# A change to a kernel

A Trainium2 kernel in raw Bass. Each change is traced through the code before it is run; then its result is given, and at the end why.

## The inputs

The reference program's inputs, by name, type and shape:

~~~text
x: float32 [32, 128, 256]
ctx_1024: float32 [32, 128, 256]
g_xattn: float32 [1]
g_ffn: float32 [1]
L0_xattn_wq_w: float32 [256, 256]
L0_xattn_wq_b: float32 [256]
L0_xattn_wk_w: float32 [256, 256]
L0_xattn_wk_b: float32 [256]
L0_xattn_wv_w: float32 [256, 256]
L0_xattn_wv_b: float32 [256]
L0_xattn_dense_w: float32 [256, 256]
L0_xattn_dense_b: float32 [256]
L0_ffn_router_w: float32 [256, 14]
L0_ffn_w1: float32 [14, 256, 512]
L0_ffn_b1: float32 [14, 512]
L0_ffn_w2: float32 [14, 512, 256]
L0_ffn_b2: float32 [14, 256]
~~~

## The kernel

This version passes the check below. Parts that the changes do not touch are left out, as marked.

~~~python
from contextlib import ExitStack
import numpy as np
import concourse.bass as bass
from concourse import mybir
P = 128
B = 32
D = 256
DC = D // P
H = 16
DH = D // H
HQ = 4
QUADS = H // HQ
RT = 32
HT = RT // DH
VB = 32
HG = H // DC
E = 14
F = 512
FC = F // P
TOK = B * P
REGION = TOK + P
SLOTS = (TOK - E) // P + E
R = 5
IDLE_ROWS = (SLOTS - TOK // P) * P
ROW = 2 * D
NEG = -1.0e9
EPS = 1e-5
NO_TOKEN = TOK
NAMES = E * REGION + IDLE_ROWS
LOGIT = D
RANK = LOGIT + 16
HEAD_OF = [ch * HG + HT * q + v for q in range(QUADS) for ch in range(DC) for v in range(HT)]
B1_AT = DC * F
B2_AT = B1_AT + FC
UPW = B2_AT + D
# ... lines 36 to 39 left out
ALU = mybir.AluOpType
ACT = mybir.ActivationFunctionType
AX_X = mybir.AxisListType.X
CONST_COLS = {}
# ... lines 44 to 66 left out
    def __init__(self, i, k):
        self.i, self.k = i, k
        self.n = i * 4 + k
        self.slot = k % 4
        self.par = k % 2
        self.round = i + k // 4
        self.static = isinstance(i, int)
    def ok(self, last=B - 1):
        return not self.static or 0 <= self.n <= last
    def back(self, k):
        return Batch(self.i, self.k - k)
def wait(eng, sem, value):
    if isinstance(value, int) and value <= 0:
        return
    eng.wait_ge(sem, value)
def run_steps(eng, step, deepest=9):
    first = -(-deepest // 4)
    for t in range(4 * first):
        step(Batch(0, t))
    with eng.Fori(first, B // 4) as i:
        for j in range(4):
            step(Batch(i, j))
    for t in range(B, B + deepest):
        step(Batch(B // 4, t - B))
def flamingo_kernel(nc, x, ctxt, gates, wq, wk, wv, wd, bqk, bv, bd, rw, w1b, w2, consts, out):
    token_rows = nc.dram_tensor("token_rows", [TOK + P, ROW], F32, kind="Internal").ap()
    token_names = nc.dram_tensor("token_names", [NAMES, 2], I32, kind="Internal").ap()
    x_view = x.rearrange("b s d -> s b d")
    out_rows = out.rearrange("b s d -> (b s) d")
    with ExitStack() as ctx:
        def sb(name, shape, dt=F32):
            return ctx.enter_context(nc.sbuf_tensor(name, shape, dt))
        def sem(name):
            return ctx.enter_context(nc.semaphore(name))
        w_ring = sb("w_ring", [P, R, UPW])
        W2 = sb("W2", [P, E, FC, D])
        C = sb("C", [P, consts.shape[1]])
        def const(name):
            a, b = CONST_COLS[name]
            return C[:, a:b]
        ident = const("ident")
        later_bf = sb("later_bf", [P, HQ, RT], BF16)
        rows_of_bf = sb("rows_of_bf", [P, P // RT, P], BF16)
        before_bf = sb("before_bf", [P, P], BF16)
        ones_bf = sb("ones_bf", [P, P], BF16)
        rows = sb("rows", [P, 4, ROW])
        gate_raw = sb("gate_raw", [P, 2])
        gate = sb("gate", [P, 2])
        half = sb("half", [P, 1])
        logits = sb("logits", [P, 4, E])
        onehot = sb("onehot", [P, 2, E], BF16)
        pair_seen = sb("pair_seen", [P, E], BF16)
        seen = sb("seen", [P, E], BF16)
# ... lines 120 to 134 left out
        stats2 = sb("stats2", [P, 4, 6])
        moments2 = sb("moments2", [P, 4, 2])
        rstd2 = sb("rstd2", [P, 4, 2])
# ... lines 138 to 140 left out
        ARENA = 16000
        arena = sb("arena", [P, ARENA])
        taken = [0]
        def part(n):
            taken[0] += n
            assert taken[0] <= ARENA, taken
            return arena[:, taken[0] - n:taken[0]]
        wq_sb = part(DC * D).rearrange("p (c n) -> p c n", c=DC)
        wk_sb = part(DC * D).rearrange("p (c n) -> p c n", c=DC)
        wv_sb = part(DC * D).rearrange("p (c n) -> p c n", c=DC)
        wd_sb = part(DC * D).rearrange("p (c n) -> p c n", c=DC)
        rw_sb = part(DC * E).rearrange("p (c n) -> p c n", c=DC)
        bqk_sb = part(2 * DC)
        bv_sb = part(DC)
        resid_bias = part(D)
# ... lines 156 to 161 left out
        k_t = part(D).rearrange("p (c s) -> p c s", c=DC)
        k_masked = part(2 * DC * HT * P).rearrange("p (r c v s) -> p r c v s", r=2, c=DC, v=HT)
# ... lines 164 to 169 left out
        bd_rep = attn_t
        bv_rep = x_biased[:, 3, :].rearrange("p (c s) -> p c s", c=DC)
# ... lines 172 to 192 left out
        bank = [ctx.enter_context(nc.psum_tensor(f"bank{k}", [P, 512], F32)) for k in range(8)]
        hid_bank = [bank[k] for k in (0, 1, 2, 6, 7)]
        small_loaded = sem("small_loaded")
        consts_loaded = sem("consts_loaded")
        attn_w_loaded = sem("attn_w_loaded")
        experts_loaded = sem("experts_loaded")
        x_loaded = [sem(f"x_loaded{r}") for r in range(4)]
        c_loaded = [sem(f"c_loaded{r}") for r in range(4)]
        idle_written = sem("idle_written")
        setup_pool = sem("setup_pool")
        tanh_done = sem("tanh_done")
        consts_cast = sem("consts_cast")
        bv_spread = sem("bv_spread")
        out_bias_done = sem("out_bias_done")
        resid_bias_ready = sem("resid_bias_ready")
# ... lines 208 to 215 left out
        k_masked_ready = sem("k_masked_ready")
# ... lines 217 to 219 left out
        rstd2_ready = sem("rstd2_ready")
        scores_ready = sem("scores_ready")
# ... lines 222 to 224 left out
        k_ready = sem("k_ready")
# ... lines 226 to 231 left out
        wd_scaled = sem("wd_scaled")
# ... lines 233 to 240 left out
        stats2_done = sem("stats2_done")
        moments2_ready = sem("moments2_ready")
        rstd2_step = sem("rstd2_step")
        h_ready = sem("h_ready")
# ... lines 245 to 249 left out
        seen_ready = sem("seen_ready")
# ... lines 251 to 255 left out
        pool_waits = sem("pool_waits")
        vector_waits = sem("vector_waits")
        counts_done = sem("counts_done")
        table_step = sem("table_step")
# ... lines 260 to 266 left out
        base_ready = sem("base_ready")
# ... lines 268 to 272 left out
        block = ctx.enter_context(nc.Block())
        @block.sync
        def _(sp):
            sp.dma_start(C[:, :], consts).then_inc(consts_loaded, 16)
            def hold(sem_, value):
                wait(sp, sem_, value)
                if not isinstance(value, int):
                    sp.sem_inc(load_waits, 1)
            def load(b):
                hold(x_used, b.n - 3)
                hold(xn_ready, b.n - 3)
                sp.dma_start(x_in[:, b.slot, :], x_view[:, bass.ds(b.n, 1), :]
                             .rearrange("s b d -> s (b d)")).then_inc(x_loaded[b.slot], 16)
                hold(v_done, b.n - 3)
                sp.dma_start(c_in[:, b.slot, :, :].rearrange("p c s -> p (c s)"),
                             ctxt[:, bass.ds(b.n, 1), :].rearrange("p b n -> p (b n)")
                             ).then_inc(c_loaded[b.slot], 16)
            def store(b):
                hold(h_ready, b.n + 1)
                sp.dma_start(token_rows[bass.ds(b.n * P, P), :], rows[:, b.slot, :]).then_inc(row_stored[b.slot], 16)
            def step(t):
                if t.ok():
                    load(t)
                b = t.back(6)
                if b.ok():
                    store(b)
                if t.static and t.n == 0:
                    for dst, src in ((wq_sb, wq), (wk_sb, wk), (wv_sb, wv), (wd_sb, wd), (rw_sb, rw)):
                        sp.dma_start(dst, src).then_inc(attn_w_loaded, 16)
            run_steps(sp, step)
            for r in range(4):
                hold(name_stored[r], 16 * (B // 4) + 16)
            hold(tables_ready, 1)
            def load_names(r, s):
                row = sp.value_load(slot_rows[0:1, bass.ds(s, 1)], min_val=0, max_val=NAMES - P)
                sp.dma_start(slot_names[:, bass.ds(s, 1), :].rearrange("p s o -> p (s o)"), token_names[bass.ds(row, P), :]
                             ).then_inc(names_loaded[r], 16)
            def load_up(r, s):
                ex = sp.value_load(slot_expert[0:1, bass.ds(s, 1)], min_val=0, max_val=E - 1)
                sp.dma_start(w_ring[:, r, :], w1b[bass.ds(ex, 1), :, :].rearrange("e p n -> (e p) n")
                             ).then_inc(up_loaded[r], 16)
            for k in range(R):
                load_names(k, k)
                load_up(k, k)
            with sp.Fori(1, SLOTS // R) as i:
                for k in range(R):
                    hold(names_loaded[k], i * 16)
                    load_names(k, i * R + k)
                    hold(hid_t_ready, i * R + (k - R + 1))
                    hold(base_ready, i * R + (k - R + 1))
                    load_up(k, i * R + k)
        @block.gpsimd
        def _(pool):
            done = [0]
            def link(ins):
                done[0] += 1
                ins.then_inc(setup_pool, 1)
                pool.wait_ge(setup_pool, done[0])
            pool.memset(half[:, :], -0.5)
            pool.memset(values, 0.0)
            pool.memset(seen[:, :], 0.0)
            pool.memset(ones_bf[:, :], 1.0)
            link(pool.memset(rows[:, 3, :], 0.0))
            pool.dma_start(token_rows[TOK:TOK + P, :], rows[:, 3, :]).then_inc(idle_written, 16)
            no_names = k_masked.rearrange("p r c v s -> p (r c v s)").bitcast(I32)[:, 0:NAMES // P * 2]
            link(pool.memset(no_names, NO_TOKEN))
            blank = token_names.rearrange("(p n) o -> p (n o)", p=P)
            for r in range(4):
                n = slice(r * NAMES // P // 2, (r + 1) * NAMES // P // 2)
                pool.dma_start(blank[:, n], no_names[:, n]).then_inc(name_stored[r], 16)
            pool.wait_ge(idle_written, 16)
            for r in range(4):
                pool.wait_ge(name_stored[r], 16)
            pool.wait_ge(consts_loaded, 16)
            pool.wait_ge(resid_bias_ready, 1)
            def hold(sem_, value):
                wait(pool, sem_, value)
                if not isinstance(value, int):
                    pool.sem_inc(pool_waits, 1)
            def inverse_std(b, var, rs, counter, done_):
                pool.tensor_scalar(rs[:, b.slot, 0:1], var, EPS, None, ALU.add).then_inc(counter, 1)
                hold(counter, b.n + 1)
                pool.tensor_tensor(rs[:, b.slot, 1:2], rs[:, b.slot, 0:1], half[:, :], ALU.pow).then_inc(done_, 1)
            def step(t):
                a1, a2, c, h, g = t.back(1), t.back(2), t.back(4), t.back(5), t.back(9)
                if c.ok():
                    hold(rinv_ready, c.n + 1)
                    hold(mixed_done, t.n - 4)
                    for gr in range(DC):
                        ins = pool.tensor_copy(
                            rinv_rep[:, gr * P:(gr + 1) * P].rearrange("p (j e w) -> p j e w", j=HQ, e=HT),
                            rinv[:, gr * HG:(gr + 1) * HG].rearrange("p (e j o) -> p j e o", j=HQ, o=1)
                            .to_broadcast([P, HQ, HT, DH]))
                    ins.then_inc(rinv_rep_ready, 1)
                if h.ok():
                    hold(moments2_ready, h.n + 1)
                    inverse_std(h, moments2[:, h.slot, 1:2], rstd2, rstd2_step, rstd2_ready)
                if a1.ok():
                    hold(moments_ready, a1.n + 1)
                    inverse_std(a1, moments[:, a1.slot, 1:2], rstd, rstd_step, rstd_ready)
                if a2.ok():
                    hold(x_loaded[a2.slot], (a2.round + 1) * 16)
                    hold(x2_ready, a2.n - 3)
                    pool.tensor_tensor(x_biased[:, a2.slot, :], x_in[:, a2.slot, :], resid_bias,
                                       ALU.add).then_inc(x_used, 1)
                    hold(k_ready, a2.n + 1)
                    hold(scores_ready, a2.n - 1)
                    for ch in range(DC):
                        ins = pool.tensor_tensor(
                            k_masked[:, a2.par, ch, :, :],
                            k_t[:, ch, :].rearrange("p (o s) -> p o s", o=1).to_broadcast([P, HT, P]),
                            const("headmask").rearrange("p (v o) -> p v o", o=1).to_broadcast([P, HT, P]),
                            ALU.mult)
                    ins.then_inc(k_masked_ready, 1)
                if g.ok() and g.par == 1:
                    for b in (g.back(1), g):
                        hold(name_stored[b.slot], b.round * 16 + 16)
                        pool.tensor_copy(name[:, b.slot, 0:1],
                                         const("token")[:, bass.ds(b.n, 1)]).then_inc(token_written, 1)
                    hold(token_written, g.n + 1)
                    hold(pos_ready, g.n + 1)
                    hold(weight_ready, g.n + 1)
                    for b in (g.back(1), g):
                        pool.indirect_dma_start(
                            out=token_names, out_offset=bass.IndirectOffsetOnAxis(ap=pos[:, b.slot:b.slot + 1], axis=0),
                            in_=name[:, b.slot, :], in_offset=None).then_inc(name_stored[b.slot], 16)
            run_steps(pool, step)
            for r in range(4):
                hold(row_stored[r], 16 * (B // 4))
            hold(tables_ready, 1)
            def fetch(r, s, rnd):
                hold(names_loaded[r], rnd * 16 + 16)
                pool.tensor_copy(fetch_idx[:, r:r + 1], slot_names[:, bass.ds(s, 1), 0]).then_inc(fetch_named, 1)
                hold(fetch_named, s + 1)
                pool.indirect_dma_start(
                    out=g_rows[:, r, :], out_offset=None, in_=token_rows,
                    in_offset=bass.IndirectOffsetOnAxis(ap=fetch_idx[:, r:r + 1], axis=0)
                ).then_inc(rows_fetched[r], 16)
            def store(r, s):
                hold(idx_ready, s + 1)
                hold(out_ready, s + 1)
                pool.indirect_dma_start(
                    out=out_rows, out_offset=bass.IndirectOffsetOnAxis(ap=g_name[:, r, 0:1], axis=0),
                    in_=g_out[:, r, :], in_offset=None, bounds_check=TOK - 1, oob_is_err=False
                ).then_inc(out_stored[r], 16)
            for k in range(R):
                fetch(k, k, 0)
            with pool.Fori(0, SLOTS // R - 1) as i:
                for k in range(R):
                    store(k, i * R + k)
                    fetch(k, i * R + (k + R), i + 1)
            for k in range(R):
                store(k, SLOTS - R + k)
            for k in range(R):
                pool.wait_ge(out_stored[k], 16 * (SLOTS // R))
        @block.scalar
        def _(act):
            act.dma_start(gate_raw[:, :], gates.to_broadcast([P, 2])).then_inc(small_loaded, 16)
            act.dma_start(bqk_sb, bqk).then_inc(small_loaded, 16)
            act.dma_start(bv_sb, bv).then_inc(small_loaded, 16)
            act.dma_start(bd_rep, bd.to_broadcast([P, D])).then_inc(small_loaded, 16)
            act.wait_ge(small_loaded, 64)
            act.activation(gate[:, :], gate_raw[:, :], ACT.Tanh).then_inc(tanh_done, 1)
            for e in range(E):
                act.dma_start(W2[:, e, :, :].rearrange("p c n -> p (c n)"), w2[e]).then_inc(experts_loaded, 16)
            def step(t):
                a, b, d, e = t.back(2), t.back(3), t.back(6), t.back(7)
                def exponentials(q):
                    act.wait_ge(max_ready, b.n * 4 + (q + 1))
                    wait(act, probs_transposed, b.n * 4 + (q - 3))
                    for v in range(HQ):
                        h = q * HQ + v
                        ins = act.activation(probs[:, q, v, :], bank[q][:, v * P:(v + 1) * P], ACT.Exp,
                                             bias=negmax[:, b.par, h:h + 1], accum_out=rsum[:, b.par, h:h + 1])
                    ins.then_inc(probs_ready, 1)
                def transposed_probs(q):
                    act.wait_ge(probs_transposed, b.n * 4 + (q + 1))
                    wait(act, av_done, b.n)
                    act.activation(probs_t[:, q, :, :].rearrange("p v s -> p (v s)"),
                                   bank[4 + q % 2][:, :], ACT.Copy).then_inc(probs_t_scalar, 1)
                if a.ok() or d.ok():
                    lo, hi = (0 if a.ok() else DC), (4 if d.ok() else DC)
                    act.wait_ge(xh_transposed, t.n - 1)
                    wait(act, mixed_done, t.n - 4)
                    if a.ok():
                        wait(act, qk_done, a.n - 1)
                    act.activation(xh_t[:, t.par, lo:hi, :].rearrange("p c s -> p (c s)"),
                                   bank[6][:, lo * P:hi * P], ACT.Copy).then_inc(xh_ready, 1)
                if b.ok():
                    for q in range(3):
                        exponentials(q)
                if a.ok():
                    act.wait_ge(q_ready, a.n + 1)
                    wait(act, k_masked_ready, a.n)
                    for ch in range(DC):
                        ins = act.activation(k_t[:, ch, :], bank[6][:, (DC + ch) * P:(DC + ch + 1) * P],
                                             ACT.Identity, bias=bqk_sb[:, DC + ch:DC + ch + 1])
                    ins.then_inc(k_ready, 1)
                if b.ok():
                    exponentials(3)
                if a.ok():
                    act.wait_ge(v_done, a.n + 1)
                    wait(act, av_done, a.n - 3)
                    for e_ in range(HT):
                        ins = act.activation(values[:, a.slot, e_, :, e_ * DH:(e_ + 1) * DH],
                                             bank[0][:, e_ * P:(e_ + 1) * P].rearrange("p (h w) -> p h w", h=HG),
                                             ACT.Copy)
                    ins.then_inc(v_raw_ready, 1)
                if e.ok() and e.par == 1:
                    act.wait_ge(shifted_ready, e.n + 1)
                    act.activation(exp_logits[:, :, :], shifted[:, :, :], ACT.Exp).then_inc(exp_logits_ready, 2)
                if b.ok():
                    transposed_probs(2)
                    transposed_probs(3)
            run_steps(act, step)
            def gelu(k, s, rnd):
                act.wait_ge(up_loaded[k], rnd * 16 + 16)
                act.wait_ge(hid_done, s + 1)
                for ch in range(FC):
                    ins = act.activation(hid_t[:, k, ch, :], hid_bank[k][:, ch * P:(ch + 1) * P], ACT.Gelu,
                                         bias=w_ring[:, k, B1_AT + ch:B1_AT + ch + 1])
                ins.then_inc(hid_t_ready, 1)
            with act.Fori(0, SLOTS // R) as i:
                for k in range(R):
                    gelu(k, i * R + k, i)
        @block.vector
        def _(dve):
            dve.wait_ge(consts_loaded, 16)
            dve.tensor_copy(rows_of_bf[:, :, :].rearrange("p g q -> p (g q)"), const("rows_of"))
            dve.tensor_copy(later_bf[:, :, :], const("later").rearrange("p (o k) -> p o k", o=1)
                            .to_broadcast([P, HQ, RT]))
            dve.tensor_copy(before_bf[:, :], const("before")).then_inc(consts_cast, 1)
            dve.wait_ge(small_loaded, 64)
            dve.tensor_copy(bv_rep, bv_sb.rearrange("p (c o) -> p c o", o=1).to_broadcast([P, DC, P])
                            ).then_inc(bv_spread, 1)
            dve.wait_ge(out_bias_done, 1)
            dve.tensor_tensor(resid_bias, bank[7][:, 0:D], bd_rep, ALU.add).then_inc(bv_spread, 1)
            dve.wait_ge(bv_spread, 2)
            dve.wait_ge(tanh_done, 1)
            dve.tensor_scalar(resid_bias, resid_bias, gate[:, 0:1], None, ALU.mult).then_inc(resid_bias_ready, 1)
            dve.tensor_scalar(wd_sb, wd_sb, gate[:, 0:1], None, ALU.mult).then_inc(wd_scaled, 1)
            def step(t):
                a, a1, a2, b, c, h, e, f = t, t.back(1), t.back(2), t.back(3), t.back(4), t.back(5), t.back(7), t.back(8)
                def maxima(q):
                    dve.wait_ge(scores_ready, b.n + 1)
                    dve.tensor_reduce(negmax[:, b.par, q * HQ:(q + 1) * HQ],
                                      bank[q][:, :].rearrange("p (v k) -> p v k", v=HQ),
                                      axis=AX_X, op=ALU.max, negate=True).then_inc(max_ready, 1)
                def transposed_probs(q):
                    dve.wait_ge(probs_transposed, b.n * 4 + (q + 1))
                    wait(dve, av_done, b.n)
                    dve.tensor_copy(probs_t[:, q, :, :].rearrange("p v s -> p (v s)"),
                                    bank[4 + q % 2][:, :]).then_inc(probs_t_vector, 1)
                def normed(n, dst, src, mom, rs, ready, signal):
                    dve.wait_ge(ready, n.n + 1)
                    dve.tensor_scalar(dst, src, mom[:, n.slot, 0:1], rs[:, n.slot, 1:2],
                                      ALU.subtract, ALU.mult).then_inc(signal, 1)
                if b.ok():
                    maxima(0)
# ... lines 532 to 534 left out
                if b.ok():
                    for q in range(1, QUADS):
                        maxima(q)
                mixed = c.ok() or e.ok() or (f.ok() and f.par == 1)
                if mixed:
                    dve.wait_ge(mixed_done, t.n - 3)
                if c.ok():
                    ins = dve.tensor_copy(rinv_t, bank[5][:, 0:D])
                    ins.then_inc(rinv_t_ready, 1)
                if a.ok():
                    dve.wait_ge(stats_done, a.n + 1)
                    dve.sem_inc(vector_waits, 1)
                    dve.bn_aggr(moments[:, a.slot, :], stats[:, a.slot, :]).then_inc(moments_ready, 1)
                if c.ok():
                    dve.wait_ge(rinv_t_ready, c.n + 1)
                    dve.wait_ge(av_done, c.n + 1)
                    wait(dve, dense_done, c.n)
                    dve.tensor_tensor(attn_t, bank[7][:, 0:D], rinv_t, ALU.mult).then_inc(attn_ready, 1)
                if mixed:
                    if e.ok():
# ... lines 555 to 565 left out
                if a2.ok():
                    dve.wait_ge(qk_done, a2.n + 1)
                    wait(dve, scores_ready, a2.n - 1)
                    for ch in range(DC):
# ... lines 570 to 572 left out
                if e.ok() and e.par == 1:
# ... lines 574 to 582 left out
                    dve.tensor_tensor(route_order[:, :, :], route_eq[:, :, :],
                                      const("first").rearrange("p (o e) -> p o e", o=1).to_broadcast([P, 2, E]),
                                      ALU.mult).then_inc(route_step, 1)
                    dve.wait_ge(route_step, base + 3)
                    dve.tensor_reduce(route_pick[:, :], route_order[:, :, :], axis=AX_X,
# ... lines 588 to 592 left out
                if c.ok():
# ... lines 594 to 596 left out
                    dve.tensor_tensor(rows[:, c.slot, D:2 * D], bank[7][:, D:2 * D], x_biased[:, c.slot, :],
                                      ALU.add).then_inc(x2_ready, 1)
                if b.ok():
                    transposed_probs(0)
                    transposed_probs(1)
                if a1.ok():
                    wait(dve, xh_transposed, a1.n - 1)
                    normed(a1, xn[:, a1.par, :], x_in[:, a1.slot, :], moments, rstd, rstd_ready, xn_ready)
                if c.ok():
                    dve.wait_ge(x2_ready, c.n + 1)
                    dve.bn_stats(stats2[:, c.slot, :], rows[:, c.slot, D:2 * D]).then_inc(stats2_done, 1)
                if b.ok():
                    dve.wait_ge(probs_ready, b.n * 4 + 4)
                    wait(dve, rinv_rep_ready, b.n)
                    dve.reciprocal(rinv[:, :], rsum[:, b.par, :]).then_inc(rinv_ready, 1)
                if h.ok():
                    normed(h, rows[:, h.slot, 0:D], rows[:, h.slot, D:2 * D], moments2, rstd2, rstd2_ready, h_ready)
                if f.ok() and f.par == 1:
                    base = (f.n - 1) * 4
                    dve.wait_ge(exp_logits_ready, f.n + 1)
                    dve.tensor_reduce(exp_sum[:, :], exp_logits[:, :, :], axis=AX_X,
                                      op=ALU.add).then_inc(route_step, 1)
                    dve.tensor_tensor(pair_seen[:, :], onehot[:, 0, :], onehot[:, 1, :],
                                      ALU.add).then_inc(route_step, 1)
                    dve.wait_ge(mixed_ready, t.n - 3)
                    dve.tensor_tensor(rank_at[:, :, :], rank_at[:, :, :], onehot[:, :, :],
                                      ALU.mult).then_inc(route_step, 1)
                    dve.wait_ge(route_step, base + 5)
                    dve.reciprocal(exp_inv[:, :], exp_sum[:, :]).then_inc(route_step, 1)
                    dve.wait_ge(route_step, base + 6)
                    dve.tensor_tensor(seen[:, :], seen[:, :], pair_seen[:, :], ALU.add).then_inc(seen_ready, 2)
                    dve.wait_ge(route_step, base + 7)
                    dve.tensor_reduce(pos_f[:, :], rank_at[:, :, :], axis=AX_X,
                                      op=ALU.add).then_inc(pos_summed, 2)
                    dve.wait_ge(route_step, base + 8)
                    for n in (f.back(1), f):
                        wait(dve, name_stored[n.slot], n.round * 16 + 16)
                    dve.tensor_scalar(name[:, f.slot - 1:f.slot + 1, 1].bitcast(F32),
                                      exp_inv[:, :], gate[:, 1:2], None, ALU.mult).then_inc(weight_ready, 2)
                    dve.wait_ge(pos_summed, f.n + 1)
                    dve.tensor_copy(pos[:, f.slot - 1:f.slot + 1], pos_f[:, :]).then_inc(pos_ready, 2)
                if c.ok():
                    dve.wait_ge(stats2_done, c.n + 1)
                    dve.sem_inc(vector_waits, 1)
                    dve.bn_aggr(moments2[:, c.slot, :], stats2[:, c.slot, :]).then_inc(moments2_ready, 1)
            run_steps(dve, step)
            done = [0]
            def link(ins):
                done[0] += 1
                ins.then_inc(table_step, 1)
                dve.wait_ge(table_step, done[0])
            def over_e(ap, n):
                return ap.rearrange("p (s o) -> p s o", o=1).to_broadcast([P, n, E])
            def over_s(ap):
                return ap.rearrange("p (o e) -> p o e", o=1).to_broadcast([P, SLOTS, E])
            dve.wait_ge(counts_done, 1)
            dve.memset(t_one, 1.0)
            link(dve.tensor_copy(t_cnt, bank[7][:, 0:E]))
# ... lines 655 to 659 left out
            link(dve.tensor_tensor(t_a, over_s(t_cum), over_e(const("slot"), SLOTS), ALU.is_le))
# ... lines 661 to 663 left out
            link(dve.tensor_tensor(t_c, const("slot"), t_c, ALU.subtract))
# ... lines 665 to 670 left out
            def up(r, s):
                dve.wait_ge(gx_transposed, s + 1)
                dve.tensor_copy(g_xt[:, r, :, :].rearrange("p c s -> p (c s)"), bank[3][:, 0:D]).then_inc(gx_ready, 1)
            def base(r, s, rnd):
                wait(dve, out_stored[r], rnd * 16)
                dve.tensor_copy(g_name[:, r, :], slot_names[:, bass.ds(s, 1), :].rearrange("p s o -> p (s o)")
                                ).then_inc(idx_ready, 1)
                dve.wait_ge(up_loaded[r], rnd * 16 + 16)
                dve.wait_ge(idx_ready, s + 1)
                dve.scalar_tensor_tensor(g_base[:, r, :], w_ring[:, r, B2_AT:B2_AT + D], g_name[:, r, 1:2].bitcast(F32),
                                         g_rows[:, r, D:2 * D], ALU.mult, ALU.add).then_inc(base_ready, 1)
            def result(r, s):
                dve.wait_ge(base_ready, s + 1)
                dve.wait_ge(y_done, s + 1)
                dve.scalar_tensor_tensor(g_out[:, r, :], bank[5][:, 0:D], g_name[:, r, 1:2].bitcast(F32),
                                         g_base[:, r, :], ALU.mult, ALU.add).then_inc(out_ready, 1)
            def slot(k, s, rnd, ahead=True):
                base(k, s, rnd)
                if ahead:
                    up((k + 2) % R, s + 2)
                result(k, s)
# ... lines 692 to 699 left out
                slot(k, SLOTS - R + k, SLOTS // R - 1, ahead=k + 2 < R)
        @block.tensor
        def _(pe):
            pe.wait_ge(attn_w_loaded, 16 * 5)
            pe.wait_ge(bv_spread, 1)
            for ch in range(DC):
                ins = pe.matmul(bank[7][:, 0:D], bv_rep[:, ch, :], wd_sb[:, ch, :], start=(ch == 0), stop=(ch == DC - 1))
            ins.then_inc(out_bias_done, 1)
            pe.wait_ge(resid_bias_ready, 1)
            pe.wait_ge(consts_cast, 1)
            pe.wait_ge(wd_scaled, 1)
            def step(t):
                a, b, c, d, e, f = (t.back(k) for k in (2, 3, 4, 6, 7, 8))
                def scores():
                    for g in range(P // RT):
                        for q in range(QUADS):
                            rt = slice(RT * q, RT * q + RT)
                            pe.matmul(bank[q][:, :].rearrange("p (v k) -> p v k", v=HQ)[:, :, g * RT:(g + 1) * RT],
                                      rows_of_bf[rt, g, :], later_bf[rt, :, :], start=(g == 0), stop=False)
                    for ch in range(DC):
                        for q in range(QUADS):
                            rt = slice(RT * q, RT * q + RT)
                            ins = pe.matmul(bank[q][:, ch * HT * P:(ch + 1) * HT * P], q_t[rt, b.par, ch, :],
                                            k_masked[rt, b.par, ch, :, :].rearrange("p v k -> p (v k)"),
                                            start=False, stop=(ch == DC - 1))
                    ins.then_inc(scores_ready, 1)
                def transpose_probs(q):
                    pe.wait_ge(probs_ready, b.n * 4 + (q + 1))
                    for v in range(HQ):
                        ins = pe.transpose(bank[4 + q % 2][:, v * P:(v + 1) * P], probs[:, q, v, :], ident)
                    ins.then_inc(probs_transposed, 1)
                def attend():
                    for q in range(QUADS):
                        g, e_ = q // HT, q % HT
                        for j in range(HQ):
                            ins = pe.matmul(bank[7][VB * j:VB * (j + 1), g * P:(g + 1) * P],
                                            values[:, c.slot, e_, g * HQ + j, :], probs_t[:, q, j, :],
                                            start=(e_ == 0), stop=(e_ == 1))
                    ins.then_inc(av_done, 1)
                if b.ok():
                    pe.wait_ge(q_ready, b.n + 1)
                    pe.wait_ge(k_masked_ready, b.n + 1)
                    pe.wait_ge(v_raw_ready, b.n + 1)
                    scores()
                if a.ok():
                    pe.wait_ge(xn_ready, a.n + 1)
                    for ch in range(DC):
                        ins = pe.transpose(bank[6][:, ch * P:(ch + 1) * P], xn[:, a.par, ch * P:(ch + 1) * P], ident)
                if d.ok():
                    pe.wait_ge(h_ready, d.n + 1)
                    if not a.ok():
                        pe.wait_ge(xh_ready, t.n - 2)
# ... lines 752 to 773 left out
                if f.ok() and f.par == 1:
                    pe.wait_ge(onehot_ready, f.n + 1)
                    wait(pe, seen_ready, f.n - 1)
                    if not b.ok():
                        pe.wait_ge(mixed_ready, t.n - 4)
# ... lines 779 to 785 left out
                if c.ok() or e.ok() or (f.ok() and f.par == 1):
                    ins.then_inc(mixed_done, 1)
                if a.ok():
                    pe.wait_ge(xh_ready, t.n - 1)
                    pe.wait_ge(c_loaded[a.slot], (a.round + 1) * 16)
                    for k, w in ((0, wq_sb), (1, wk_sb)):
                        for half_ in range(DC):
# ... lines 793 to 796 left out
                                                start=(ch == 0), stop=(ch == DC - 1))
                    ins.then_inc(qk_done, 1)
                if c.ok():
                    pe.wait_ge(attn_ready, c.n + 1)
                    for ch in range(DC):
                        ins = pe.matmul(bank[7][:, D:2 * D], attn_t[:, ch * P:(ch + 1) * P], wd_sb[:, ch, :],
                                        start=(ch == 0), stop=(ch == DC - 1))
# ... lines 804 to 807 left out
                        pe.wait_ge(mixed_ready, t.n - 3)
                    transpose_probs(1)
                if a.ok():
                    for ch in range(DC):
                        ins = pe.matmul(bank[0][:, 0:D], c_in[:, a.slot, ch, :], wv_sb[:, ch, :],
                                        start=(ch == 0), stop=(ch == DC - 1))
                    ins.then_inc(v_done, 1)
                if b.ok():
                    for q in (2, 3):
                        pe.wait_ge(probs_t_vector, b.n * 2 + (q - 1))
                        transpose_probs(q)
            run_steps(pe, step)
            pe.wait_ge(seen_ready, B)
            pe.matmul(bank[7][:, 0:E], ones_bf[:, :], seen[:, :], start=True, stop=True).then_inc(counts_done, 1)
            pe.wait_ge(tables_ready, 1)
            pe.wait_ge(experts_loaded, 16 * E)
            def up_in(r, s, rnd):
                pe.wait_ge(rows_fetched[r], rnd * 16 + 16)
                if not (isinstance(s, int) and s == 0):
                    pe.wait_ge(gx_ready, s)
                for ch in range(DC):
                    ins = pe.transpose(bank[3][:, ch * P:(ch + 1) * P], g_rows[:, r, ch * P:(ch + 1) * P], ident)
                ins.then_inc(gx_transposed, 1)
            def expert(s):
                return pe.value_load(slot_expert[0:1, bass.ds(s, 1)], min_val=0, max_val=E - 1)
            def up(r, s, rnd):
                pe.wait_ge(up_loaded[r], rnd * 16 + 16)
                pe.wait_ge(gx_ready, s + 1)
                for f in range(FC):
                    for ch in range(DC):
                        at = ch * F + f * P
                        ins = pe.matmul(hid_bank[r][:, f * P:(f + 1) * P], w_ring[:, r, at:at + P], g_xt[:, r, ch, :],
                                        start=(ch == 0), stop=(ch == DC - 1))
                ins.then_inc(hid_done, 1)
            def down(r, s):
                ex = expert(s)
                pe.wait_ge(hid_t_ready, s + 1)
                if not (isinstance(s, int) and s == 0):
                    pe.wait_ge(out_ready, s)
                for ch in range(FC):
                    ins = pe.matmul(bank[5][:, 0:D], hid_t[:, r, ch, :],
                                    W2[:, bass.ds(ex, 1), ch, :].rearrange("p e n -> p (e n)"),
                                    start=(ch == 0), stop=(ch == FC - 1))
                ins.then_inc(y_done, 1)
            def slot(k, s, rnd, left=R):
                if left > 2:
                    up_in((k + 2) % R, s + 2, rnd + (k + 2) // R)
                if left > 1:
                    up((k + 1) % R, s + 1, rnd + (k + 1) // R)
                down(k, s)
# ... lines 858 to 867 left out
def kernel(x, ctx_1024, g_xattn, g_ffn, L0_xattn_wq_w, L0_xattn_wq_b, L0_xattn_wk_w, L0_xattn_wk_b,
# ... lines 869 to 872 left out
    def in_chunks(w):
        return np.asarray(w).reshape(-1, P, w.shape[-1]).transpose(1, 0, 2)
    def column(v):
        return np.asarray(v).reshape(-1, P).T
    def dims(slots):
        return np.concatenate([np.arange(HEAD_OF[q * HQ + j] * DH, (HEAD_OF[q * HQ + j] + 1) * DH) for q, j in slots])
# ... lines 879 to 901 left out
    aps = [nc.dram_tensor(name, a.shape, mybir.dt.from_np(a.dtype), kind="ExternalInput").ap()
           for name, a in arrays.items()]
    out = nc.dram_tensor("out", (B, P, D), F32, kind="ExternalOutput").ap()
# ... lines 905 to 908 left out
~~~

## The check

Each version is built for the chip and then run in the instruction-level simulator with its race detector on. The run must end, and the outputs must be finite and agree with the reference within bounds. A version can fail by a data race, a semaphore race, a deadlock, NaN or inf, wrong values, a read of memory that it has not written, or a refusal by the build. The simulator fills memory that was never written with NaN and refuses most reads of bytes that still belong to an earlier tile. The race detector takes semaphore waits and drains, with what follows from them, as order. Queue order serves between TensorE's matmuls and transposes, except in the row-tile case below; on another engine it does not order a compute instruction's write after an earlier compute instruction's read, whatever the distance. It also counts as data races, when nothing orders them, two engines on one PSUM bank and 32-partition quadrant, reads included; two matmuls from different row tiles of one tiling mode into one bank and quadrant; and two Pool instructions in which different Q7 cores both read or both write the same 16 partitions, the cores being counted from each operand's start partition. A wait on an engine's compute instruction covers its earlier compute instructions. Most reads of SBUF or PSUM bytes last written under another tensor's name are refused, padding included.

## Change 1, to the kernel above

~~~diff
--- before.py
+++ after.py
@@ -194,7 +194,9 @@
         hid_bank = [bank[k] for k in (0, 1, 2, 6, 7)]
         small_loaded = sem("small_loaded")
         consts_loaded = sem("consts_loaded")
-        attn_w_loaded = sem("attn_w_loaded")
+        qk_w_loaded = sem("qk_w_loaded")
+        v_w_loaded = sem("v_w_loaded")
+        out_w_loaded = sem("out_w_loaded")
         experts_loaded = sem("experts_loaded")
         x_loaded = [sem(f"x_loaded{r}") for r in range(4)]
         c_loaded = [sem(f"c_loaded{r}") for r in range(4)]
@@ -273,7 +275,6 @@
         block = ctx.enter_context(nc.Block())
         @block.sync
         def _(sp):
-            sp.dma_start(C[:, :], consts).then_inc(consts_loaded, 16)
             def hold(sem_, value):
                 wait(sp, sem_, value)
                 if not isinstance(value, int):
@@ -293,12 +294,17 @@
             def step(t):
                 if t.ok():
                     load(t)
-                b = t.back(6)
+                if t.static and t.n == 0:
+                    sp.dma_start(C[:, :], consts).then_inc(consts_loaded, 16)
+                    for dst, src, loaded in ((wk_sb, wk, qk_w_loaded), (wq_sb, wq, qk_w_loaded), (wv_sb, wv, v_w_loaded),
+                                             (wd_sb, wd, out_w_loaded), (rw_sb, rw, out_w_loaded)):
+                        sp.dma_start(dst, src).then_inc(loaded, 16)
+                b = t.back(7)
                 if b.ok():
                     store(b)
-                if t.static and t.n == 0:
-                    for dst, src in ((wq_sb, wq), (wk_sb, wk), (wv_sb, wv), (wd_sb, wd), (rw_sb, rw)):
-                        sp.dma_start(dst, src).then_inc(attn_w_loaded, 16)
+                if t.static and 5 <= t.n < 12:
+                    for e in (2 * (t.n - 5), 2 * (t.n - 5) + 1):
+                        sp.dma_start(W2[:, e, :, :].rearrange("p c n -> p (c n)"), w2[e]).then_inc(experts_loaded, 16)
             run_steps(sp, step)
             for r in range(4):
                 hold(name_stored[r], 16 * (B // 4) + 16)
@@ -340,11 +346,6 @@
             for r in range(4):
                 n = slice(r * NAMES // P // 2, (r + 1) * NAMES // P // 2)
                 pool.dma_start(blank[:, n], no_names[:, n]).then_inc(name_stored[r], 16)
-            pool.wait_ge(idle_written, 16)
-            for r in range(4):
-                pool.wait_ge(name_stored[r], 16)
-            pool.wait_ge(consts_loaded, 16)
-            pool.wait_ge(resid_bias_ready, 1)
             def hold(sem_, value):
                 wait(pool, sem_, value)
                 if not isinstance(value, int):
@@ -353,6 +354,16 @@
                 pool.tensor_scalar(rs[:, b.slot, 0:1], var, EPS, None, ALU.add).then_inc(counter, 1)
                 hold(counter, b.n + 1)
                 pool.tensor_tensor(rs[:, b.slot, 1:2], rs[:, b.slot, 0:1], half[:, :], ALU.pow).then_inc(done_, 1)
+            def mask_keys(n):
+                hold(k_ready, n.n + 1)
+                hold(scores_ready, n.n - 1)
+                for ch in range(DC):
+                    ins = pool.tensor_tensor(
+                        k_masked[:, n.par, ch, :, :],
+                        k_t[:, ch, :].rearrange("p (o s) -> p o s", o=1).to_broadcast([P, HT, P]),
+                        const("headmask").rearrange("p (v o) -> p v o", o=1).to_broadcast([P, HT, P]),
+                        ALU.mult)
+                ins.then_inc(k_masked_ready, 1)
             def step(t):
                 a1, a2, c, h, g = t.back(1), t.back(2), t.back(4), t.back(5), t.back(9)
                 if c.ok():
@@ -370,20 +381,21 @@
                 if a1.ok():
                     hold(moments_ready, a1.n + 1)
                     inverse_std(a1, moments[:, a1.slot, 1:2], rstd, rstd_step, rstd_ready)
+                first = a2.static and a2.n == 0
+                if first:
+                    pool.wait_ge(idle_written, 16)
+                    for r in range(4):
+                        pool.wait_ge(name_stored[r], 16)
+                    pool.wait_ge(consts_loaded, 16)
+                    mask_keys(a2)
+                    pool.wait_ge(resid_bias_ready, 1)
                 if a2.ok():
                     hold(x_loaded[a2.slot], (a2.round + 1) * 16)
                     hold(x2_ready, a2.n - 3)
                     pool.tensor_tensor(x_biased[:, a2.slot, :], x_in[:, a2.slot, :], resid_bias,
                                        ALU.add).then_inc(x_used, 1)
-                    hold(k_ready, a2.n + 1)
-                    hold(scores_ready, a2.n - 1)
-                    for ch in range(DC):
-                        ins = pool.tensor_tensor(
-                            k_masked[:, a2.par, ch, :, :],
-                            k_t[:, ch, :].rearrange("p (o s) -> p o s", o=1).to_broadcast([P, HT, P]),
-                            const("headmask").rearrange("p (v o) -> p v o", o=1).to_broadcast([P, HT, P]),
-                            ALU.mult)
-                    ins.then_inc(k_masked_ready, 1)
+                    if not first:
+                        mask_keys(a2)
                 if g.ok() and g.par == 1:
                     for b in (g.back(1), g):
                         hold(name_stored[b.slot], b.round * 16 + 16)
@@ -419,8 +431,9 @@
                 fetch(k, k, 0)
             with pool.Fori(0, SLOTS // R - 1) as i:
                 for k in range(R):
+                    hold(base_ready, i * R + (k + 1))
+                    fetch(k, i * R + (k + R), i + 1)
                     store(k, i * R + k)
-                    fetch(k, i * R + (k + R), i + 1)
             for k in range(R):
                 store(k, SLOTS - R + k)
             for k in range(R):
@@ -433,8 +446,6 @@
             act.dma_start(bd_rep, bd.to_broadcast([P, D])).then_inc(small_loaded, 16)
             act.wait_ge(small_loaded, 64)
             act.activation(gate[:, :], gate_raw[:, :], ACT.Tanh).then_inc(tanh_done, 1)
-            for e in range(E):
-                act.dma_start(W2[:, e, :, :].rearrange("p c n -> p (c n)"), w2[e]).then_inc(experts_loaded, 16)
             def step(t):
                 a, b, d, e = t.back(2), t.back(3), t.back(6), t.back(7)
                 def exponentials(q):
@@ -497,20 +508,22 @@
                     gelu(k, i * R + k, i)
         @block.vector
         def _(dve):
-            dve.wait_ge(consts_loaded, 16)
-            dve.tensor_copy(rows_of_bf[:, :, :].rearrange("p g q -> p (g q)"), const("rows_of"))
-            dve.tensor_copy(later_bf[:, :, :], const("later").rearrange("p (o k) -> p o k", o=1)
-                            .to_broadcast([P, HQ, RT]))
-            dve.tensor_copy(before_bf[:, :], const("before")).then_inc(consts_cast, 1)
-            dve.wait_ge(small_loaded, 64)
-            dve.tensor_copy(bv_rep, bv_sb.rearrange("p (c o) -> p c o", o=1).to_broadcast([P, DC, P])
-                            ).then_inc(bv_spread, 1)
-            dve.wait_ge(out_bias_done, 1)
-            dve.tensor_tensor(resid_bias, bank[7][:, 0:D], bd_rep, ALU.add).then_inc(bv_spread, 1)
-            dve.wait_ge(bv_spread, 2)
-            dve.wait_ge(tanh_done, 1)
-            dve.tensor_scalar(resid_bias, resid_bias, gate[:, 0:1], None, ALU.mult).then_inc(resid_bias_ready, 1)
-            dve.tensor_scalar(wd_sb, wd_sb, gate[:, 0:1], None, ALU.mult).then_inc(wd_scaled, 1)
+            def cast_constants():
+                dve.wait_ge(consts_loaded, 16)
+                dve.tensor_copy(rows_of_bf[:, :, :].rearrange("p g q -> p (g q)"), const("rows_of"))
+                dve.tensor_copy(later_bf[:, :, :], const("later").rearrange("p (o k) -> p o k", o=1)
+                                .to_broadcast([P, HQ, RT]))
+                dve.tensor_copy(before_bf[:, :], const("before")).then_inc(consts_cast, 1)
+                dve.wait_ge(small_loaded, 64)
+                dve.tensor_copy(bv_rep, bv_sb.rearrange("p (c o) -> p c o", o=1).to_broadcast([P, DC, P])
+                                ).then_inc(bv_spread, 1)
+            def fold_gate():
+                dve.wait_ge(out_bias_done, 1)
+                dve.tensor_tensor(resid_bias, bank[7][:, 0:D], bd_rep, ALU.add).then_inc(bv_spread, 1)
+                dve.wait_ge(bv_spread, 2)
+                dve.wait_ge(tanh_done, 1)
+                dve.tensor_scalar(resid_bias, resid_bias, gate[:, 0:1], None, ALU.mult).then_inc(resid_bias_ready, 1)
+                dve.tensor_scalar(wd_sb, wd_sb, gate[:, 0:1], None, ALU.mult).then_inc(wd_scaled, 1)
             def step(t):
                 a, a1, a2, b, c, h, e, f = t, t.back(1), t.back(2), t.back(3), t.back(4), t.back(5), t.back(7), t.back(8)
                 def maxima(q):
@@ -535,6 +548,9 @@
                 if b.ok():
                     for q in range(1, QUADS):
                         maxima(q)
+                last = c.static and c.n == B - 1
+                if h.static and h.n == B - 1:
+                    normed(h, rows[:, h.slot, 0:D], rows[:, h.slot, D:2 * D], moments2, rstd2, rstd2_ready, h_ready)
                 mixed = c.ok() or e.ok() or (f.ok() and f.par == 1)
                 if mixed:
                     dve.wait_ge(mixed_done, t.n - 3)
@@ -602,14 +618,22 @@
                 if a1.ok():
                     wait(dve, xh_transposed, a1.n - 1)
                     normed(a1, xn[:, a1.par, :], x_in[:, a1.slot, :], moments, rstd, rstd_ready, xn_ready)
+                    if a1.static and a1.n == 0:
+                        cast_constants()
+                    if a1.static and a1.n == 1:
+                        fold_gate()
                 if c.ok():
                     dve.wait_ge(x2_ready, c.n + 1)
                     dve.bn_stats(stats2[:, c.slot, :], rows[:, c.slot, D:2 * D]).then_inc(stats2_done, 1)
+                if c.ok() and last:
+                    dve.wait_ge(stats2_done, c.n + 1)
+                    dve.sem_inc(vector_waits, 1)
+                    dve.bn_aggr(moments2[:, c.slot, :], stats2[:, c.slot, :]).then_inc(moments2_ready, 1)
                 if b.ok():
                     dve.wait_ge(probs_ready, b.n * 4 + 4)
                     wait(dve, rinv_rep_ready, b.n)
                     dve.reciprocal(rinv[:, :], rsum[:, b.par, :]).then_inc(rinv_ready, 1)
-                if h.ok():
+                if h.ok() and not (h.static and h.n == B - 1):
                     normed(h, rows[:, h.slot, 0:D], rows[:, h.slot, D:2 * D], moments2, rstd2, rstd2_ready, h_ready)
                 if f.ok() and f.par == 1:
                     base = (f.n - 1) * 4
@@ -624,7 +648,8 @@
                     dve.wait_ge(route_step, base + 5)
                     dve.reciprocal(exp_inv[:, :], exp_sum[:, :]).then_inc(route_step, 1)
                     dve.wait_ge(route_step, base + 6)
-                    dve.tensor_tensor(seen[:, :], seen[:, :], pair_seen[:, :], ALU.add).then_inc(seen_ready, 2)
+                    if not (f.static and f.n == B - 1):
+                        dve.tensor_tensor(seen[:, :], seen[:, :], pair_seen[:, :], ALU.add).then_inc(seen_ready, 2)
                     dve.wait_ge(route_step, base + 7)
                     dve.tensor_reduce(pos_f[:, :], rank_at[:, :, :], axis=AX_X,
                                       op=ALU.add).then_inc(pos_summed, 2)
@@ -635,7 +660,7 @@
                                       exp_inv[:, :], gate[:, 1:2], None, ALU.mult).then_inc(weight_ready, 2)
                     dve.wait_ge(pos_summed, f.n + 1)
                     dve.tensor_copy(pos[:, f.slot - 1:f.slot + 1], pos_f[:, :]).then_inc(pos_ready, 2)
-                if c.ok():
+                if c.ok() and not last:
                     dve.wait_ge(stats2_done, c.n + 1)
                     dve.sem_inc(vector_waits, 1)
                     dve.bn_aggr(moments2[:, c.slot, :], stats2[:, c.slot, :]).then_inc(moments2_ready, 1)
@@ -700,14 +725,6 @@
                 slot(k, SLOTS - R + k, SLOTS // R - 1, ahead=k + 2 < R)
         @block.tensor
         def _(pe):
-            pe.wait_ge(attn_w_loaded, 16 * 5)
-            pe.wait_ge(bv_spread, 1)
-            for ch in range(DC):
-                ins = pe.matmul(bank[7][:, 0:D], bv_rep[:, ch, :], wd_sb[:, ch, :], start=(ch == 0), stop=(ch == DC - 1))
-            ins.then_inc(out_bias_done, 1)
-            pe.wait_ge(resid_bias_ready, 1)
-            pe.wait_ge(consts_cast, 1)
-            pe.wait_ge(wd_scaled, 1)
             def step(t):
                 a, b, c, d, e, f = (t.back(k) for k in (2, 3, 4, 6, 7, 8))
                 def scores():
@@ -736,12 +753,21 @@
                                             values[:, c.slot, e_, g * HQ + j, :], probs_t[:, q, j, :],
                                             start=(e_ == 0), stop=(e_ == 1))
                     ins.then_inc(av_done, 1)
+                if b.static and b.n == 0:
+                    pe.wait_ge(out_w_loaded, 16 * 2)
+                    pe.wait_ge(bv_spread, 1)
+                    for ch in range(DC):
+                        ins = pe.matmul(bank[7][:, 0:D], bv_rep[:, ch, :], wd_sb[:, ch, :], start=(ch == 0), stop=(ch == DC - 1))
+                    ins.then_inc(out_bias_done, 1)
+                    pe.wait_ge(consts_cast, 1)
                 if b.ok():
                     pe.wait_ge(q_ready, b.n + 1)
                     pe.wait_ge(k_masked_ready, b.n + 1)
                     pe.wait_ge(v_raw_ready, b.n + 1)
                     scores()
                 if a.ok():
+                    if a.static and a.n == 0:
+                        pe.wait_ge(consts_loaded, 16)
                     pe.wait_ge(xn_ready, a.n + 1)
                     for ch in range(DC):
                         ins = pe.transpose(bank[6][:, ch * P:(ch + 1) * P], xn[:, a.par, ch * P:(ch + 1) * P], ident)
@@ -786,6 +812,8 @@
                 if c.ok() or e.ok() or (f.ok() and f.par == 1):
                     ins.then_inc(mixed_done, 1)
                 if a.ok():
+                    if a.static and a.n == 0:
+                        pe.wait_ge(qk_w_loaded, 16 * 2)
                     pe.wait_ge(xh_ready, t.n - 1)
                     pe.wait_ge(c_loaded[a.slot], (a.round + 1) * 16)
                     for k, w in ((0, wq_sb), (1, wk_sb)):
@@ -797,6 +825,8 @@
                                                 start=(ch == 0), stop=(ch == DC - 1))
                     ins.then_inc(qk_done, 1)
                 if c.ok():
+                    if c.static and c.n == 0:
+                        pe.wait_ge(wd_scaled, 1)
                     pe.wait_ge(attn_ready, c.n + 1)
                     for ch in range(DC):
                         ins = pe.matmul(bank[7][:, D:2 * D], attn_t[:, ch * P:(ch + 1) * P], wd_sb[:, ch, :],
@@ -808,6 +838,8 @@
                         pe.wait_ge(mixed_ready, t.n - 3)
                     transpose_probs(1)
                 if a.ok():
+                    if a.static and a.n == 0:
+                        pe.wait_ge(v_w_loaded, 16)
                     for ch in range(DC):
                         ins = pe.matmul(bank[0][:, 0:D], c_in[:, a.slot, ch, :], wv_sb[:, ch, :],
                                         start=(ch == 0), stop=(ch == DC - 1))
@@ -817,8 +849,10 @@
                         pe.wait_ge(probs_t_vector, b.n * 2 + (q - 1))
                         transpose_probs(q)
             run_steps(pe, step)
-            pe.wait_ge(seen_ready, B)
-            pe.matmul(bank[7][:, 0:E], ones_bf[:, :], seen[:, :], start=True, stop=True).then_inc(counts_done, 1)
+            pe.matmul(bank[7][:, 0:E], ones_bf[:, :], seen[:, :], start=True, stop=False)
+            for r in range(2):
+                ins = pe.matmul(bank[7][:, 0:E], ones_bf[:, :], onehot[:, r, :], start=False, stop=(r == 1))
+            ins.then_inc(counts_done, 1)
             pe.wait_ge(tables_ready, 1)
             pe.wait_ge(experts_loaded, 16 * E)
             def up_in(r, s, rnd):
~~~

### Trace

1. Hunks, in order.
- `attn_w_loaded` becomes `qk_w_loaded`, `v_w_loaded` and `out_w_loaded`.
- SP: the `C` load and weight loads follow load(0); store uses `t.back(7)`; W2 loads go in steps 5 to 11.
- Pool: five setup waits on four kinds of semaphore leave the prologue for step 2; `mask_keys` is factored out, and batch 0 is masked before the `resid_bias_ready` wait.
- Pool slot loop: a `base_ready` hold, then fetch, then store.
- Scalar: W2 loads removed.
- Vector: setup split into `cast_constants` (step 1) and `fold_gate` (step 2). The last batch's bn_aggr and normed move earlier, and the last `seen` add is dropped.
- PE: the prologue goes into steps 2, 3 and 4. Counts are three accumulating matmuls in bank 7.

2. Do the W2 loads cover all experts? `run_steps` gives first = ceil(9/4) = 3, so static steps are 0..11. `5 <= t.n < 12` gives pairs 0,1 through 12,13: 14 loads, 224 increments, equal to `16 * E`. Tail steps have n >= 32, so there is no repeat. W2 is its own tensor, read only after `experts_loaded`.

3. Are weights landed before each read? wq and wk: PE waits `qk_w_loaded` 32, the full sum of two DMAs. wv: 16 before the V matmul. wd and rw: 32 at PE step 3; rw is first needed by later router work on the same PE. `wd_sb` is scaled by Vector after `out_bias_done`, which follows PE's wait, so the DMA write is ordered. `ident` is read at PE step 2 after `consts_loaded`. Row casts are read at step 3 after `consts_cast`. `bqk_sb` on Vector follows the `small_loaded` wait of step 1.

4. Does startup deadlock? Pool step 1 needs only `moments_ready` 1 from Vector step 0. Vector step 1 writes xn(0), casts, and raises `bv_spread` to 1. PE step 2 transposes, projects, and does V. Scalar needs `q_ready` 1, from Vector step 2 before `fold_gate`, then raises `k_ready`. Vector normed(1) needs `rstd_ready` 2, which Pool step 2 raises in its a1 part, before `first`. `fold_gate` waits for `out_bias_done`; PE issues it at the head of step 3 with only `out_w_loaded` and `bv_spread` 1 needed. PE then waits `k_masked_ready` 1; Pool gives that before `resid_bias_ready`. Vector finishes the fold and Pool proceeds. No cycle. SP load(4) needs `x_used` 1, also reached without load(4).

5. Is bank 7 safe without PE's `resid_bias_ready` wait? Vector reads `bank[7][:, 0:D]` in step 2. PE's next write there is attend for batch 0, in step 4. In PE step 3, `pe.wait_ge(probs_t_vector, b.n * 2 + (q - 1))` for q=2 needs 1, incremented by Vector step 3, after the fold. A wait on an engine's compute instruction covers its earlier compute instructions, so the read is ordered. The same path covers `bd_rep`'s reuse as `attn_t` only on Vector itself; there `av_done` 1 comes from PE after that wait, so the read precedes the write. `bv_rep` lies in x_biased slot 3, which Pool writes at batch 3, after `resid_bias_ready`, which follows PE's read.

6. Are the setup buffers protected? `no_names` occupies k_masked. SLOTS = 31 + 14 = 45, idle rows 13*128, NAMES/P = 462 + 13 = 475, so 950 words of 1024. Four `name_stored` waits precede `mask_keys(a2)`, the first write of k_masked. The `rows[:, 3]` DMA is waited in Pool step 2; Vector writes slot 3 at step 7 with data from Pool's later x_biased chain. The `values` memset precedes `link`; Scalar's write at step 2 follows `rstd_ready` through xn and PE, so it is ordered. `half` is memset before the link too.

7. Can store at back(7) block? Vector step t writes rows for batch t-4, over batch t-8, stored at SP step t-1. Before that store, load(t-1) needs `x_used` t-4, `xn_ready` t-4 and `v_done` t-4: Pool step t-3, Vector step t-4, PE step t-3. All precede Vector step t. The wait for `row_stored` by Vector is in lines left out (step); the store's value and order per slot do not change. The last store, n=31, is at t=38, inside 0..40.

8. Tail of Vector. At t=35, c.n=31: bn_stats, wait 32, bn_aggr early, and the later copy is skipped by `not last`, so `moments2_ready` ends at 32. The old Vector reader of moments2 slot 3 is normed(27) at step 32; PE step 33 waits `h_ready` 28, and Vector step 35 waits `mixed_done` 32, later on PE. At t=36 normed(31) needs `rstd2_ready` 32: Pool step 36 h needs `moments2_ready` 32, already given. The second normed is excluded. In Fori, `static` is false and h.n stays at most 26.

9. Are the counts whole and ordered? Before the final pair, `seen` holds batches 0..29, `seen_ready` 30. At f.n=31 PE waits `onehot_ready` 32 and `seen_ready` 30. The sum seen + onehot[0] + onehot[1] gives batches 0..31, with no update of either afterwards. Is any waiter left for 32? PE's was removed, and printed code has no other. `start` is true only on the first, `stop` on the last, all BF16 operands with 128 partitions. The last bank 7 reader is Vector's x2 add at step 35, covered by PE's `h_ready` 32 wait at step 37.

10. Does losing the `seen_ready` 32 chain expose Vector's table writes? `counts_done` now covers Vector only up to the onehot write of step 38. The table views' placement (lines 172 to 192) is left out. Arena views printed, such as `attn_t` and x_biased, are last touched by Vector at step 35 and stay covered. Routing tensors shown (`onehot`, `seen`, `pair_seen`) are separate tensors. No printed line shows an overlap.

11. Pool slot loop. Fetch(s+5) overwrites g_rows[r] after `base_ready` s+1. That covers Vector's read. PE's transposes of g_rows[r]: Vector's up(s) waits `gx_transposed` s+1 two slots before base(s), for s >= 2; for s = 0, 1 the prologue is partly left out, but slot 0 issues up(2), placing up(0) and up(1) earlier. `gx_transposed` also follows `rows_fetched`, so `fetch_idx` is free. Is there a cycle? At s=5, base(5) waits `out_stored[0]` 16, from store(0), issued in trip 0. Fetch(10) needs names round 2, whose SP trip follows `base_ready` and `hid_t_ready` of slots up to 4. PE reaches down(5) with up_in(7), fetched in trip 0. Last loop trip i=7, k=4: s=39, fetch 44, the last slot. No cycle.

12. Forecast: no failure found. The riskiest new access is the early overwrite of g_rows, closed by `hold(base_ready, i * R + (k + 1))` together with Vector's earlier `gx_transposed` wait. Next is bank 7 at startup, closed by `probs_t_vector`. The remaining doubt is the unseen table aliases of step 10.

Verdict before the run: it passes the check (chance of passing: 80 in 100).

### Result

The version passed the check. It also gave the right result on a Trainium2 chip.

## Why change 1 passed

A near version failed with a data race:

~~~text
RaceCondition: Single-core race (core 0)
WRITE(seen) without proper synchronization with prior op READ(seen) which is PE instruction #2499, but this WRITE is only synchronized with PE instructions through #2498.
Prior Instruction I-5364 :  PE Matmult out=[dt.float32@bank7_set:[[512, 128], [1, 14]]] in=[dt.bfloat16@seen_set:[[14, 128], [1, 14]], dt.bfloat16@ones_bf_set:[[128, 128], [1, 128]]] start_tensor_calc=True stop_tensor_calc=False tile_size=(128, 128) tile_position=(0, 0) 
[cut]
~~~

From that version to this one:

~~~diff
--- before.py
+++ after.py
@@ -649,5 +649,6 @@
                     dve.reciprocal(exp_inv[:, :], exp_sum[:, :]).then_inc(route_step, 1)
                     dve.wait_ge(route_step, base + 6)
-                    dve.tensor_tensor(seen[:, :], seen[:, :], pair_seen[:, :], ALU.add).then_inc(seen_ready, 2)
+                    if not (f.static and f.n == B - 1):
+                        dve.tensor_tensor(seen[:, :], seen[:, :], pair_seen[:, :], ALU.add).then_inc(seen_ready, 2)
                     dve.wait_ge(route_step, base + 7)
                     dve.tensor_reduce(pos_f[:, :], rank_at[:, :, :], axis=AX_X,
~~~

The easiest place to break is the last update of `seen`. The old kernel held its one count matmul behind `pe.wait_ge(seen_ready, B)`, so Vector's last add had finished before PE read `seen`. The change drops that wait and counts `seen` plus `onehot[:, 0, :]` plus `onehot[:, 1, :]` on PE. The right `seen` is then the one holding batches 0 to 29, which PE knows from `wait(pe, seen_ready, f.n - 1)`, value 30 at f.n = 31.

The near version still ran the last add. Its message names WRITE(seen) against the matmul reading `seen_set` and `ones_bf_set` into `bank7_set` with `start_tensor_calc=True stop_tensor_calc=False`, the first of the three count matmuls. Vector was synchronized with PE only through #2498, and the read is #2499. An add landing before that read would also count the last pair twice; this is not run.

`if not (f.static and f.n == B - 1):` removes that write. f.n = 31 falls in the unrolled tail, so the guard holds there, and `seen_ready` ends at 30 with no printed wait for 32. The deciding rule, from the check and the message, is that a write needs a semaphore order after another engine's earlier read. Both one-hot halves are covered by `onehot_ready` 32.

The trace in hindsight. The forecast was right. Step 9 decided it: `seen` holds batches 0 to 29, the one-hot pair adds 30 and 31, and nothing updates either afterwards. The near run confirms that point, although step 12 ranked g_rows as riskiest.

Step 1 is false in "five setup waits on four kinds of semaphore": the removed Pool block has four wait calls, which execute seven waits (1 + 4 + 1 + 1).

Step 10's table aliases, step 7's wait on `row_stored`, step 9's "last bank 7 reader" and step 11's prologue for slots 0 and 1 rested partly on left-out lines. The pass settles them for the checker; the chip run gave the right result.

To carry over. When a final reduction takes its last terms directly and drops its wait on the accumulator, check that the accumulator's last update is gone too, both for the order of its write against the read and for counting terms twice.
